# A change to a kernel

A Trainium2 kernel in raw Bass. Each change is traced through the code before it is run; then its result is given, and at the end why.

## The inputs

From the reference program:

~~~python
kernel_name = 'mk_adj_preln_d4_adj_r2_0abb9e'
~~~

The reference program's inputs, by name, type and shape:

~~~text
x: float32 [2048, 128]
adj: float32 [2048, 2048]
L0_gnn_W: float32 [128, 128]
L0_gnn_b: float32 [128]
L1_gnn_W1: float32 [64, 128]
L1_gnn_W2: float32 [64, 64]
L1_gnn_W3: float32 [64, 128]
L1_gnn_U1: float32 [2, 128, 128]
L1_gnn_U2: float32 [2, 128, 128]
L1_gnn_ln_g: float32 [128]
L1_gnn_ln_b: float32 [128]
L2_gnn_W: float32 [128, 128]
L3_gnn_weight: float32 [128, 128]
L3_gnn_bias: float32 [128]
~~~

## The kernel

This version passes the check below. Parts that the changes do not touch are left out, as marked.

~~~python
from contextlib import ExitStack, contextmanager
import numpy as np
import concourse.bass as bass
from concourse import mybir
ALU = mybir.AluOpType
ACT = mybir.ActivationFunctionType
AX = mybir.AxisListType
F32 = mybir.dt.float32
I32 = mybir.dt.int32
U8 = mybir.dt.uint8
P = 128
N = 2048
NT = N // P
DA = 64
BK = 512
G = BK // P
NB = NT // G
# ... lines 18 to 30 left out
UNIT = 2 * P
UNITS = N // UNIT
# ... lines 33 to 40 left out
MAXNORM = float(np.float32(1.0 - 1e-5))
CLIP = float(np.float32(1.0 - 1e-7))
ATANH_MAXNORM = 0.5 * float(np.log((1.0 + MAXNORM) / (1.0 - MAXNORM)))
TINY = 1e-15
W1T, W3T, W2T, U1T, U2T, L2WT, L3WT = 0, 1, 2, 3, 5, 7, 8
B0, LNG, LNB, B3 = 0, 1, 2, 3
class Steps:
    def __init__(self, eng, sem):
        self.eng, self.sem, self.base, self.n = eng, sem, 0, 0
    def put(self, ins):
        ins.then_inc(self.sem, 1)
        self.n += 1
    def wait(self, back=0):
        self.eng.wait_ge(self.sem, self.base + self.n - back)
# ... lines 55 to 61 left out
    def loop(self, i, trips, each):
        at = self.base + self.n
# ... lines 64 to 67 left out
def over(ap, shape):
    return ap.unsqueeze(2).to_broadcast(shape)
def gnn_kernel(nc, x, adj, W0, b0, W1, W2, W3, U1, U2, ln_g, ln_b, L2W, L3W, b3, out):
# ... lines 71 to 77 left out
    with ExitStack() as ctx:
# ... lines 79 to 82 left out
        AT = sb("AT", [P, UNITS, NT, UNIT])
        row = AT[:, :, :, :].rearrange("p u j c -> p (u j c)").rearrange("p (r n) -> p r n", n=N)
        EA = sb("EA", [P, G, N])
# ... lines 86 to 88 left out
        R = sb("R", [P, NT, P])
        XT = sb("XT", [P, N])
        XR = XT[:, :].rearrange("p (t c) -> p t c", c=P)
        keys = K[0:DA, :, :].rearrange("p t c -> p (t c)")
        wide_keys = K[:, :, :].rearrange("p t c -> p (t c)")
        ST = [sb(f"ST{i}", [P, BK]) for i in range(2)]
        T = sb("T", [P, G, P])
        WT = sb("WT", [P, 9, P])
        BC = sb("BC", [P, 4, P])
# ... lines 98 to 118 left out
        M = EA[:, 2, :].rearrange("p (t c) -> p t c", c=P)
        xs = EA[:, 1, 0:BK]
        hs = EA[:, 1, BK:2 * BK]
        U = EA[:, 0, :].rearrange("p (t c) -> p t c", c=P)
# ... lines 123 to 130 left out
        ex = sb("ex", [P, 2, 3 * NT])
        sm = sb("sm", [P, 6, G])
# ... lines 133 to 140 left out
        soft, num, den, pa, pb, ahead, seen8, after, f_old = [se[:, m, :] for m in range(9)]
# ... lines 142 to 165 left out
        hy = EA[:, 1, 2 * BK:2 * BK + 12 * NT].rearrange("p (m t) -> p m t", t=NT)
        sqj = EA[:, 3, 0:BK].rearrange("p (k c) -> p k c", c=P)
        hm = EA[:, 1, 2 * BK + 12 * NT:2 * BK + 13 * NT].bitcast(I32)
        PS = ctx.enter_context(nc.psum_tensor("PS", [P, 8, BK], F32))
        def bank(b):
            return PS[:, b, :]
        def halves(b):
            return PS[:, b, :].rearrange("p (a c) -> p a c", c=UNIT)
        def rows(b):
            return PS[:, b, :].rearrange("p (k c) -> p k c", c=P)
        names = """in_x in_small ident_ok expo_ok wt_t wt_ok nat_sum nat_act at_t at_out pw_in pw_out h_ready h_t h_st
            s_mm s_out nd_ok deg_t deg_s deg_d1 deg_d2 y_ok ps_mm ps_st ps_t ps_u ps_row ps_z z_dma
# ... lines 178 to 180 left out
            mx_mm mx_sb af_in af_out out_ok bc_dma root_ok z_summed h3_sq mx_sq
            sure_steps ksum_ok mean_mm mean_ok lnz_ok gap_ok guess_steps guess_ok
            cs_ok at_saved un_half un_st un_t un_row un_pr un_z th_ok sum_ok roots_ok fin_sq bias_ok h2_t h2_st hw_mm x2_ok zero_ok
            ln_steps ln_sq ln_var ln_pow ln_root ln_y ln_t ln_ts ln_x ln_x2 h2_act diag_ok"""
        (in_x, in_small, ident_ok, expo_ok, wt_t, wt_ok, nat_sum, nat_act, at_t, at_out, pw_in, pw_out,
         h_ready, h_t, h_st, s_mm, s_out, nd_ok, deg_t, deg_s, deg_d1, deg_d2, y_ok, ps_mm, ps_st,
# ... lines 187 to 189 left out
         m_mm, h2_ok, m_st, m_t, xc_ok, xc_t, xc_st, xc_mm, h3_ok, h3_t, h3_st, mx_mm, mx_sb, af_in,
         af_out, out_ok, bc_dma, root_ok, z_summed, h3_sq, mx_sq, sure_steps,
         ksum_ok, mean_mm, mean_ok, lnz_ok, gap_ok, guess_steps, guess_ok,
         cs_ok, at_saved, un_half, un_st, un_t, un_row, un_pr, un_z, th_ok, sum_ok, roots_ok, fin_sq, bias_ok, h2_t, h2_st, hw_mm, x2_ok, zero_ok,
# ... lines 194 to 199 left out
        out_done = [sem(f"out_done{i}") for i in range(2)]
        one_from = {"pe": (s_mm, h_t, ps_t, xc_mm, mx_mm, h3_t),
                    "act": (h_st, s_out, ps_st, mx_sb), "dve": (ps_row,)}
        def start_at_one(eng, name):
            for s in one_from[name]:
# ... lines 205 to 215 stand in the diff
            return (nat_in[t % G], 16 * (NB + 1 + t // G)) if t < RING else (nat_eb[t % G], 16)
        def turned_at(b, h):
            return bank(h if b == 0 else 4 + h)
        def summed_at(b, h):
            return bank(2 + h if b == 0 else 6 + h)
# ... lines 221 to 233 left out
        small = [(W0s, W0), (BC[:, B0, :], b0.unsqueeze(0).to_broadcast([P, P])), (raw[0:DA, 0, :], W1),
# ... lines 235 to 239 left out
        def _(sp):
# ... lines 241 to 244 left out
            for t in range(G, NT):
                done, count = row_sum_done(t - G)
                sp.wait_ge(at_t, 4 * (t - G + 1))
                sp.wait_ge(done, count)
                sp.dma_start(EA[:, t % G, :], adj_tiles[:, t, :]).then_inc(nat_in[t % G], 16)
            sp.wait_ge(deg_s, 1)
            sp.dma_start(deg_dram, ST[1][0:NT, 0:P]).then_inc(deg_d1, 16)
# ... lines 252 to 256 left out
            with sp.Fori(0, UNITS) as u:
                sp.dma_start(keep_at[:, bass.ds(u, 1), :, :], AT[:, bass.ds(u, 1), :, :]).then_inc(at_saved, 16)
# ... lines 259 to 270 left out
            def back(u):
                sp.dma_start(AT[:, u, :, :], keep_at[:, u, :, :]).then_inc(at_back[u // 2], 16)
# ... lines 273 to 279 left out
            for n, src in ((1, ln_g), (2, ln_b), (3, b3)):
                sp.dma_start(BC[:, n, :], src.unsqueeze(0).to_broadcast([P, P])).then_inc(bc_dma, 16)
            sp.wait_ge(kept_ok, 2 * NB - 1)
            for t in range(RING):
                if t >= G:
                    sp.wait_ge(m_mm, t - G + 1)
                natural_load(t)
            sp.wait_ge(kept_ok, 2 * NB)
            for t in range(RING, NT):
# ... lines 289 to 295 stand in the diff
            back(1)
            for b in range(NB):
                sp.wait_ge(out_ok, b + 1)
                sp.dma_start(out_rows[:, b * G:(b + 1) * G, :], kept_pos[b % 2]).then_inc(out_done[b % 2], 16)
            for q in range(2):
                sp.wait_ge(out_done[q], 16 * NB // 2)
        @block.gpsimd
        def _(pool):
# ... lines 304 to 307 left out
            pool.memset(ex[:, 0, :], -0.5).then_inc(expo_ok, 1)
            pool.memset(ex[:, 1, :], 0.5).then_inc(expo_ok, 1)
            pool.wait_ge(ident_ok, 1)
            pool.wait_ge(expo_ok, 2)
            def power(dst, src, e, n, count):
                pool.wait_ge(pw_in, count)
                pool.tensor_tensor(dst, src, ex[:, e, 0:n], ALU.pow).then_inc(pw_out, 1)
            with pool.Fori(0, NB) as i:
                power(sm[:, 3, :], sm[:, 2, :], 0, G, i + 1)
            n = NB
            power(Dn[:, :], rs[:, :], 0, NT, n + 1)
            power(ndr[:, :], nd[:, :], 0, NT, n + 2)
            n += 2
            def keys_zeroed(b, count):
                pool.wait_ge(x1_dma[b], 16)
                if count > 0:
                    pool.wait_ge(zero_ok, count)
# ... lines 325 to 327 left out
            pool.wait_ge(pw_out, n + NB - 1)
# ... lines 329 to 332 left out
            pool.memset(ST[1][DA:P, :], 0.0).then_inc(zero_ok, 1)
            pool.wait_ge(zero_ok, NB)
            power(sm[:, 3, :], sm[:, 2, :], 0, G, n + NB)
            n += NB
            pool.wait_ge(pw_out, n)
            keys_zeroed(NB - 1, NB)
            pool.wait_ge(zero_ok, NB + 1)
            power(esc[:, :], cs[:, :], 1, NT, n + 1)
            n += 1
            for gi in range(STEPS * NB):
# ... lines 343 to 345 left out
                pool.tensor_tensor(sZ[:, gi % 2, :], Z[:, gi % 2, :], ex[:, 1, 0:G], ALU.pow).then_inc(root_ok, 1)
# ... lines 347 to 349 left out
            pool.tensor_tensor(WT[:, U1T, :], ident[:, :], BC[:, LNG, :], ALU.mult).then_inc(diag_ok, 1)
            pool.wait_ge(diag_ok, 1)
            for i, (b, second) in enumerate(LN_ORDER):
                bt = slice(b * G, (b + 1) * G)
                pool.wait_ge(ln_sq, G * (i + 1))
                pool.tensor_scalar(nd[:, bt], nd[:, bt], 1.0 / P, LN_EPS, ALU.mult, ALU.add).then_inc(ln_var, 1)
                pool.wait_ge(ln_var, i + 1)
                pool.tensor_tensor(es[:, bt], nd[:, bt], ex[:, 0, 0:G], ALU.pow).then_inc(ln_pow, 1)
                pool.wait_ge(ln_pow, i + 1)
                pool.tensor_tensor(ri[:, bt], Dn[:, bt], es[:, bt], ALU.mult).then_inc(ln_root, 1)
                pool.wait_ge(ln_root, i + 1)
# ... lines 361 to 379 stand in the diff
                      1, 2 * G, n + 1 + b)
        @block.tensor
        def _(pe):
            def turn(dst, src):
                p = src.shape[0]
                return pe.transpose(dst, src, ident[0:p, 0:p])
            start_at_one(pe, "pe")
            pe.wait_ge(ident_ok, 1)
            with pe.Fori(0, NB) as i:
                for s in range(G):
# ... lines 390 to 403 left out
                    if s == 3:
# ... lines 405 to 407 left out
                        for k in range(4):
                            mm = pe.matmul(bank(1)[:, k * P:(k + 1) * P], ST[0][:, k * P:(k + 1) * P], W0s,
                                           start=True, stop=True)
                        mm.then_inc(s_mm, 1)
# ... lines 412 to 421 left out
            def first_rows(b):
                q = b % 2
                pe.wait_ge(ps_st, 1 + b + 1)
# ... lines 425 to 429 left out
            def unit_sums(u):
# ... lines 431 to 437 left out
                for j in range(NT):
                    if j % HALF == 0:
                        pe.wait_ge(slab_in[j // HALF], 16 * (u + 1))
                    mm = pe.matmul(bank(6)[:, 2 * P:4 * P], left[:, j, :], slab[:, j, :],
                                   start=(j == 0), stop=(j == NT - 1))
                    if j == HALF - 1:
                        mm.then_inc(un_half, 1)
# ... lines 445 to 448 left out
                mm.then_inc(un_half, 1)
            def unit_rows(u):
# ... lines 451 to 459 left out
                for k in range(2):
                    mm = pe.matmul(bank(7)[:, (2 + k) * P:(3 + k) * P], st[:, k * P:(k + 1) * P], WT[:, U1T + p, :],
                                   start=True, stop=True)
                mm.then_inc(un_pr, 1)
# ... lines 464 to 485 left out
            for b in range(NB):
                if b > 1:
                    pe.wait_ge(ps_st, 1 + b - 1)
                for j in range(NT):
                    if b == 0 and j % G == 0:
                        pe.wait_ge(y_ok, j // G + 1)
                    mm = pe.matmul(halves(4 + b % 2), R[:, j, :], AT[:, 2 * b:2 * b + 2, j, :],
# ... lines 493 to 497 left out
                mm.then_inc(ps_mm, 1)
# ... lines 499 to 504 left out
            def queries(step, g):
                src = XT if step == 0 else xaT
# ... lines 507 to 523 left out
            def means(step, g):
# ... lines 525 to 529 left out
                for k in range(G):
                    mm = pe.matmul(bank(6)[:, MEANS + G * (gi % 2) + k:MEANS + G * (gi % 2) + k + 1],
# ... lines 532 to 536 left out
            def logits(step, g, k):
# ... lines 538 to 547 left out
                for n in range(4):
                    mm = pe.matmul(bank(half(gi, k) + n), ST[1][:, k * P:(k + 1) * P],
# ... lines 550 to 558 left out
            def result_turned(step, g, k):
# ... lines 560 to 565 left out
                src = xa_rows[:, G * g + k, :] if step == 0 else T[:, k, :]
                turn(bank(7)[:, 0:P], src).then_inc(ex_turned, 1)
            def projected(step, g, k):
# ... lines 569 to 572 left out
                mm = pe.matmul(bank(7)[:, P:2 * P], ident[:, :], (hr if step == 0 else XR)[:, G * g + k, :],
                               start=False, stop=True)
                mm.then_inc(z_mm, 1)
            def attend(step, g, k, between=None):
# ... lines 577 to 594 left out
                def mults(b):
# ... lines 596 to 599 left out
                    for n in range(4):
                        j = 4 * b + n
                        mm = pe.matmul(bank(6)[:, 0:P], stg[b % 2][:, n * P:(n + 1) * P], left[:, j, :],
# ... lines 603 to 628 left out
            def rows_summed(b, h):
# ... lines 630 to 638 left out
                for k in range(2):
# ... lines 640 to 642 left out
                    mm = pe.matmul(to, ident[:, :], BC[:, LNB, :], start=False, stop=True)
                mm.then_inc(ln_x, 1)
            def multiplied(t):
                here, count = natural_in(t)
# ... lines 647 to 651 left out
                for n in range(4):
                    mm = pe.matmul(bank(n), hr[:, t, :], natural(t)[:, n * BK:(n + 1) * BK],
# ... lines 654 to 765 left out
            for n in range(NB):
                pe.wait_ge(m_st, n + 1)
                pe.wait_ge(h2_st, n + 1)
                for k in range(4):
                    mm = pe.matmul(bank(4 + n)[:, k * P:(k + 1) * P], ST[n % 2][:, k * P:(k + 1) * P],
                                   WT[:, L2WT, :], start=True, stop=True)
                mm.then_inc(m_t, 1)
            def own_part(b):
                for k in range(4):
                    mm = pe.matmul(bank(b)[:, k * P:(k + 1) * P], XT[:, (b * G + k) * P:(b * G + k + 1) * P],
                                   WT[:, L2WT, :], start=True, stop=True)
                mm.then_inc(hw_mm, 1)
            def combined(i, part):
                q = i % 2
                if part == 0:
                    pe.wait_ge(ps_st, 1 + NB + i + 1)
# ... lines 782 to 791 left out
                else:
                    pe.wait_ge(h3_st, 1 + i)
                    pe.wait_ge(mx_sb, 1 + i)
                    for k in range(4):
                        mm = pe.matmul(bank(2)[:, k * P:(k + 1) * P], hs[:, k * P:(k + 1) * P], WT[:, L3WT, :],
                                       start=True, stop=True)
                    mm.then_inc(mx_mm, 1)
            PARTS = {1: 0, 11: 1, 14: 2}
            for i in range(NB):
                b = ORDER[i]
                pe.wait_ge(ps_st, 1 + NB + i - 1)
                pe.wait_ge(at_back[b], 16 if b == NB - 1 else 32)
                for j in range(NT):
                    if i == 0 and j % G == 0:
                        pe.wait_ge(y_ok, NB + 1 + j // G)
                    mm = pe.matmul(halves(4 + i % 2), R[:, j, :], AT[:, 2 * b:2 * b + 2, j, :],
                                   start=(j == 0), stop=(j == NT - 1))
                    if i == 0 and j % G == G - 1:
                        own_part(ORDER[j // G])
                    if i > 0 and j in PARTS:
                        combined(i - 1, PARTS[j])
                mm.then_inc(ps_mm, 1)
            for part in range(3):
                combined(NB - 1, part)
            def last_rows(b):
                q = b % 2
                pe.wait_ge(ps_st, 1 + 2 * NB + b + 1)
                if b > 1:
                    pe.wait_ge(ps_row, 1 + 2 * NB + b - 1)
                    pe.wait_ge(fin_sq, G * (b - 1))
# ... lines 822 to 834 stand in the diff
            last_rows(NB - 1)
        @block.scalar
        def _(act):
            def settle():
                act.sem_inc(act_steps, 1)
            def copy(dst, src):
                return act.activation(dst, src, ACT.Copy)
            start_at_one(act, "act")
            act.preload_act_table_set("natural_log_exp_and_others")
            for dst, src in small:
                act.dma_start(dst, src).then_inc(in_small, 16)
            act.sem_inc(at_out, 4)
            row_junk = ST[1][:, :].bitcast(U8)
            for i in range(NB):
                for s in range(G):
                    t = i * G + s
                    if summed_by_act(t):
                        done, count = row_sum_done(t)
                        act.wait_ge(nat_in[s], 16 * (i + 1))
                        if count > 1:
                            act.wait_ge(done, count - 1)
                        act.activation(row_junk, EA[:, s, :], ACT.Copy, accum_out=nd[:, t:t + 1]).then_inc(done, 1)
                    for b in range(4):
                        act.wait_ge(at_t, 4 * t + b + 1)
                        settle()
                        copy(AT[:, bass.ds(2 * i + s // 2, 1), 4 * b:4 * b + 4, s % 2 * P:s % 2 * P + P]
                             .rearrange("p u j c -> p (u j) c"), rows(4 + b)).then_inc(at_out, 1)
                    if s == 2:
                        act.wait_ge(h_t, 1 + i + 1)
                        act.wait_ge(s_mm, 1 + i)
                        copy(ST[0][:, :], bank(0)).then_inc(h_st, 1)
                    if s == 3:
                        act.wait_ge(s_mm, 1 + i + 1)
                        settle()
                        copy(R[:, blk_tiles(i), :], rows(1)).then_inc(s_out, 1)
            act.wait_ge(wt_t, 1)
            copy(WT[:, 0, 0:DA], bank(4)[:, 0:DA]).then_inc(wt_ok, 1)
            copy(WT[:, 1, 0:DA], bank(4)[:, P:P + DA]).then_inc(wt_ok, 1)
            copy(WT[0:DA, 2, 0:DA], bank(4)[0:DA, 2 * P:2 * P + DA]).then_inc(wt_ok, 1)
            copy(WT[:, 3, :], bank(4)[:, 3 * P:4 * P]).then_inc(wt_ok, 1)
            copy(WT[:, 4:8, :], rows(5)).then_inc(wt_ok, 1)
            copy(WT[:, 8, :], bank(6)[:, 0:P]).then_inc(wt_ok, 1)
            act.wait_ge(deg_t, 1)
            copy(ST[1][0:NT, 0:P], bank(2)[0:NT, 0:P]).then_inc(deg_s, 1)
# ... lines 879 to 884 left out
            def first_out(b):
                act.wait_ge(ps_mm, b + 1)
                act.wait_ge(ps_t, 1 + b - 1)
                copy(ST[b % 2][:, :], bank(4 + b % 2)).then_inc(ps_st, 1)
            def hr_turned(b):
                act.wait_ge(h_t, 1 + NB + b + 1)
                copy(XT[:, b * BK:(b + 1) * BK], bank(b)).then_inc(h_st, 1)
# ... lines 892 to 906 left out
            copy(ST[0][0:DA, :], bank(7)[0:DA, :]).then_inc(t1_out, 1)
# ... lines 908 to 910 left out
            copy(ST[1][0:DA, :], bank(7)[0:DA, :]).then_inc(q_out, 1)
# ... lines 912 to 917 left out
            def queries(step, g):
                gi = NB * step + g
                act.wait_ge(t1_mm, gi + 1)
                copy(ST[0][0:DA, :], bank(7)[0:DA, :]).then_inc(t1_out, 1)
                act.wait_ge(q_mm, gi + 1)
                copy(ST[1][0:DA, :], bank(7)[0:DA, :]).then_inc(q_out, 1)
            def unit_sums(u):
# ... lines 925 to 927 left out
                copy(unit_st[u % 2], bank(6)[:, 2 * P:4 * P]).then_inc(un_st, 1)
            def unit_rows(u):
                p, c = u // UNITS, u % UNITS
                if p == 0:
                    act.wait_ge(un_t, u + 1)
                    for k in range(2):
                        j = 2 * c + k
                        o = act.activation(Xf[:, j, :], bank(6)[:, (2 + k) * P:(3 + k) * P], ACT.Copy,
                                           scale=ri[:, j:j + 1])
                    o.then_inc(un_row, 1)
                act.wait_ge(un_pr, u + 1)
                for k in range(2):
                    j = 2 * c + k
                    o = act.activation((R if p == 0 else XR)[:, j, :], bank(7)[:, (2 + k) * P:(3 + k) * P], ACT.Copy,
                                       scale=ri[:, j:j + 1])
# ... lines 943 to 946 left out
            def exponential(step, g, k):
# ... lines 948 to 956 left out
                act.activation(E[:, k, :], PS[:, b:b + 4, :].rearrange("p a b -> p (a b)"), ACT.Exp,
                               bias=negmax[:, g % 2, k:k + 1],
                               accum_out=Z[:, g % 2, k:k + 1]).then_inc(exp_ok, 1)
                if k == G - 1:
                    act.wait_ge(exp_ok, G * gi + G)
                    act.activation(lnz, Z[:, g % 2, :], ACT.Ln, scale=1.0 / N).then_inc(lnz_ok, 1)
            def guess(step, g):
                gi = NB * step + g
                act.wait_ge(gap_ok, gi + 1)
                act.activation(width, gap, ACT.Ln, scale=2.0).then_inc(guess_steps, 1)
                act.wait_ge(guess_steps, 2 * gi + 1)
                act.activation(width, width, ACT.Exp, scale=0.5).then_inc(guess_steps, 1)
# ... lines 969 to 985 left out
            def attend(step, g, k, between=None):
                gi = NB * step + g
                def result_out(k):
                    c = G * gi + k
                    act.wait_ge(ex_turned, c + 1)
                    dst = xaT[:, (G * g + k) * P:(G * g + k + 1) * P] if step == 0 else xa2T[:, k * P:(k + 1) * P]
# ... lines 992 to 1000 left out
                for b in range(4):
# ... lines 1002 to 1005 left out
                    copy(stg[b % 2], bank(4 + b % 2)).then_inc(e_copied, 1)
# ... lines 1007 to 1011 left out
                dst = xa_rows[:, G * g + k, :] if step == 0 else T[:, k, :]
                act.activation(dst, bank(6)[:, 0:P], ACT.Copy, scale=rS[:, g % 2, k:k + 1]).then_inc(ex_ok, 1)
# ... lines 1014 to 1016 left out
            def squared_rows(b, src):
                bt = slice(b * G, (b + 1) * G)
# ... lines 1019 to 1034 left out
            def turned_out(b, h):
# ... lines 1036 to 1038 left out
                copy(ST[0][:, 2 * h * P:2 * (h + 1) * P], turned_at(b, h)[:, 0:2 * P]).then_inc(ln_ts, 1)
# ... lines 1040 to 1136 left out
            for b in range(NB):
                act.wait_ge(h2_t, b + 1)
                copy(XT[:, b * BK:(b + 1) * BK], bank(4 + b)).then_inc(h2_st, 1)
            for n in range(NB):
                act.wait_ge(m_mm, NT)
# ... lines 1142 to 1149 stand in the diff
                    act.wait_ge(h3_t, 1 + c + 1)
                    act.wait_ge(mx_mm, 1 + c)
                    copy(hs, bank(1)).then_inc(h3_st, 1)
                    for k in range(G):
# ... lines 1154 to 1159 stand in the diff
                    copy(ST[i % 2][:, :], bank(4 + i % 2)).then_inc(ps_st, 1)
                if i > 0:
                    act.wait_ge(mx_mm, 1 + c + 1)
                    act.wait_ge(h3_sq, (c + 1) * G)
                    for k in range(G):
                        act.activation(sqj[:, k, :], rows(2)[:, k, :], ACT.Square,
# ... lines 1166 to 1192 stand in the diff
            v = Steps(dve, dve_steps)
            GP = [P, G, P]
            def tt(o, x0, x1, op):
                return dve.tensor_tensor(o, x0, x1, op)
            def ts(o, x0, s1, op1, s2=None, op2=None):
                return dve.tensor_scalar(o, x0, s1, s2, op1, op2) if op2 is not None else \
                    dve.tensor_scalar(o, x0, s1, None, op1)
            def stt(o, x0, s, op0, x1, op1, **k):
                return dve.scalar_tensor_tensor(out=o, in0=x0, scalar=s, in1=x1, op0=op0, op1=op1, **k)
            def total(o, x0, op=ALU.add):
                return dve.tensor_reduce(o, x0, AX.X, op)
            def squares(c, sq):
                for k in range(G):
                    v.put(stt(sq[:, k, :], c[:, k, :], 1.0, ALU.mult, c[:, k, :], ALU.mult,
                              accum_out=sm[:, 0, k:k + 1]))
                v.wait()
                ts(sm[:, 2, :], sm[:, 0, :], 1.0 / P, ALU.mult, LN_EPS, ALU.add).then_inc(pw_in, 1)
            def scaled(dst, c, count):
                dve.wait_ge(pw_out, count)
                for k in range(G):
                    v.put(ts(dst[:, k, :], c[:, k, :], sm[:, 3, k:k + 1], ALU.mult, 0.0, ALU.max))
                v.wait()
                dve.sem_inc(h_ready, 1)
# ... lines 1216 to 1237 left out
            for done, count in (row_sum_done(NT - 2), row_sum_done(NT - 1)):
                dve.wait_ge(done, count)
            dve.sem_inc(nd_ok, 1)
            v(ts(rs[:, :], nd[:, :], 1.0, ALU.add))
            dve.sem_inc(pw_in, 2)
            v(dve.reciprocal(ri[:, :], rs[:, :]))
            n = NB + 2
            dve.wait_ge(pw_out, n - 1)
            dve.wait_ge(s_out, 1 + NB)
            for b in range(NB):
                Rb = R[:, b * G:(b + 1) * G, :]
                tt(Rb, Rb, over(Dn[:, b * G:(b + 1) * G], GP), ALU.mult).then_inc(y_ok, 1)
            dve.wait_ge(s_mm, 1 + NB)
            dve.wait_ge(y_ok, NB)
# ... lines 1252 to 1268 left out
            for b in range(NB):
# ... lines 1270 to 1274 left out
                v.wait()
                dve.sem_inc(ps_row, 1)
# ... lines 1277 to 1279 left out
                v.wait()
                dve.sem_inc(x1_ok, 1)
# ... lines 1282 to 1287 left out
            def edge_degrees():
# ... lines 1289 to 1291 left out
                dve.sem_inc(cs_ok, 1)
                tt(cs[:, :], cs[:, :], es[:, :], ALU.mult).then_inc(pw_in, 1)
# ... lines 1294 to 1372 left out
            class Dyn:
# ... lines 1374 to 1376 left out
                def put(self, ins):
                    ins.then_inc(self.sem, 1)
                    self.n += 1
                def wait(self, back=0):
                    dve.wait_ge(self.sem, self.at + (self.n - back))
# ... lines 1382 to 1613 left out
            def group(E, gi, left):
# ... lines 1615 to 1627 left out
                for k in range(G):
# ... lines 1629 to 1631 left out
                    v.wait()
# ... lines 1633 to 1640 left out
                    if k == 2 and left > 0:
                        guess_first(gi + 1)
                        dve.sem_inc(th_ok, 1)
                if left > 1:
                    logit_mean(gi + 2)
                v.wait()
                v.put(total(seen8, tops[0][:, :, TOP - 1:SETS * TOP:TOP], ALU.max))
                for m in range(WINDOW // TOP):
                    if m > 0:
# ... lines 1650 to 1652 left out
                        v.wait()
                    for k in range(G):
                        v.put(dve.max(L[:, k, m * TOP:(m + 1) * TOP], tops[m % 2][:, k, :]))
                    v.wait()
                crossing_checked(q)
                doubtful()
                if left > 0:
                    surplus_below(nq, gi + 1, 0)
                    first_step(nq)
                    dve.sem_inc(th_ok, 1)
# ... lines 1663 to 1667 left out
                with dve.If(dve.snap(more[0])):
                    v.wait()
# ... lines 1670 to 1676 left out
                v.wait()
                v(ts(Sk[:, :], Sk[:, :], 1e-12, ALU.max))
                dve.reciprocal(rS[:, gi % 2, :], Sk[:, :]).then_inc(kept_ok, 1)
                if left > 0:
# ... lines 1681 to 1683 left out
                    v.wait()
# ... lines 1685 to 1704 left out
            def mean_of():
                v.wait()
                v(ts(sm[:, 1, :], sm[:, 0, :], 1.0 / P, ALU.mult))
            def squared(x0, scratch, q):
# ... lines 1709 to 1711 left out
                v.wait()
                v(ts(sm[:, 2 + 2 * q, :], sm[:, 0, :], 1.0 / P, ALU.mult, LN_EPS, ALU.add))
                dve.sem_inc(pw_in, 1)
# ... lines 1715 to 1721 left out
            def norm_c(b):
                dve.wait_ge(pw_out, n + 1)
                for t in range(b * G, (b + 1) * G):
                    v.put(stt(R[:, t, :], R[:, t, :], sm[:, 3, t % G:t % G + 1], ALU.mult, BC[:, LNG, :], ALU.mult))
                v.wait()
# ... lines 1727 to 1730 left out
                v(tt(hr[:, tiles(b), :], K[:, tiles(b), :], over(sm[:, 1, :], GP), ALU.subtract))
                squared(hr[:, tiles(b), :], sq[1], 1)
            def norm_d(b):
                dve.wait_ge(pw_out, n + 2)
                for t in range(b * G, (b + 1) * G):
                    v.put(ts(hr[:, t, :], hr[:, t, :], sm[:, 5, t % G:t % G + 1], ALU.mult, 0.0, ALU.max))
                v.wait()
                dve.sem_inc(h2_ok, 1)
# ... lines 1739 to 1742 left out
            for b in range(NB):
                dve.wait_ge(m_t, b + 1)
                v(tt(R[:, tiles(b), :], rows(4 + b), over(esc[:, tiles(b)], GP), ALU.mult))
                dve.sem_inc(y_ok, 1)
            for i in range(NB):
                b = ORDER[i]
                dve.wait_ge(hw_mm, i + 1)
                v(stt(K[:, tiles(b), :], rows(b), 1.0 / 9.0, ALU.mult, K[:, tiles(b), :], ALU.add))
                dve.sem_inc(x2_ok, 1)
            Ub = U[:, 0:G, :]
            v(tt(Ub[:, 0, :], BC[:, B3, :], BC[:, B3, :], ALU.mult))
            v(total(mxv[:, 0:1], Ub[:, 0, :]))
            v(dve.tensor_copy(hy[:, 2, :], mxv[:, 0:1].to_broadcast([P, NT])))
            dve.sem_inc(bias_ok, 1)
            mb = es
# ... lines 1758 to 1764 stand in the diff
                for k in range(G):
                    t = b * G + k
                    v.put(stt(K[:, t, :], rows(6)[:, k, :], ndr[:, t:t + 1], ALU.mult, K[:, t, :], ALU.add,
                              accum_out=sm[:, 0, k:k + 1]))
                mean_of()
                dve.sem_inc(ps_row, 1)
# ... lines 1771 to 1773 left out
                v(tt(h3[:, :, :], K[:, tiles(b), :], over(sm[:, 1, :], GP), ALU.subtract))
                squared(h3, Ub, 0)
                dve.wait_ge(pw_out, n + 1 + i)
                for k in range(G):
                    v.put(ts(h3[:, k, :], h3[:, k, :], sm[:, 3, k:k + 1], ALU.mult, 0.0, ALU.max))
                v.wait()
                dve.sem_inc(h3_ok, 1)
                if i > 0:
# ... lines 1782 to 1861 stand in the diff
                r = kept_pos[q]
                dve.wait_ge(ps_t, 1 + 2 * NB + b + 1)
                if b > 1:
                    dve.wait_ge(out_done[q], 16 * (b // 2))
                v(ts(r, rows(6 + q), 0.0, ALU.max))
                dve.sem_inc(ps_row, 1)
                for k in range(G):
                    v.put(stt(Ub[:, k, :], r[:, k, :], 1.0, ALU.mult, r[:, k, :], ALU.mult,
                              accum_out=sm[:, 1, k:k + 1]))
                v.wait()
                dve.sem_inc(pw_in, 1)
                dve.wait_ge(pw_out, n + 1 + b)
                v(ts(sm[:, 2:4, :], sm[:, 2:4, :], TINY, ALU.max))
                v.put(ts(sm[:, 4, :], sm[:, 2, :], ATANH_MAXNORM, ALU.min))
                v(dve.reciprocal(sm[:, 2, :], sm[:, 2, :]))
                v(tt(sm[:, 2, :], sm[:, 2, :], sm[:, 4, :], ALU.mult))
                v(tt(sm[:, 4, :], sm[:, 2, :], sm[:, 3, :], ALU.mult))
                v(ts(sm[:, 4, :], sm[:, 4, :], TINY, ALU.max))
# ... lines 1880 to 1886 stand in the diff
                    v.put(stt(r[:, k, :], r[:, k, :], sm[:, 2, k:k + 1], ALU.mult, K[:, b * G + k, :], ALU.add))
                v.wait()
                dve.sem_inc(out_ok, 1)
_INS = ['x', 'adj', 'L0_gnn_W', 'L0_gnn_b', 'L1_gnn_W1', 'L1_gnn_W2', 'L1_gnn_W3', 'L1_gnn_U1', 'L1_gnn_U2',
        'L1_gnn_ln_g', 'L1_gnn_ln_b', 'L2_gnn_W', 'L3_gnn_weight', 'L3_gnn_bias']
# ... lines 1892 to 1906 left out
~~~

## The check

Each version is built for the chip and then run in the instruction-level simulator with its race detector on. The run must end, and the outputs must be finite and agree with the reference within bounds. A version can fail by a data race, a semaphore race, a deadlock, NaN or inf, wrong values, a read of memory that it has not written, or a refusal by the build. The simulator fills memory that was never written with NaN and refuses most reads of bytes that still belong to an earlier tile.

## Change 1, to the kernel above

~~~diff
--- before.py
+++ after.py
@@ -205,11 +205,14 @@
                 eng.sem_inc(s, 1)
         BOTH = (0, NB)
         MEANS = P
-        LN_ROOTS = 3 * NB + 5
+        LN_ROOTS = 3 * NB + 6
         AHEAD_BLOCKS = NB - 1
         RING = G * AHEAD_BLOCKS
         LN_ORDER = ((0, 0), (0, 1), (1, 0), (1, 1), (2, 0), (2, 1))
-        ORDER = (1, 2, 3, 0)
+        ORDER = (2, 3, 1, 0)
+        FRONT = (NT // 2, NT)
+        REAR = (0, NT // 2)
+        FINAL = (4, 5, 0, 3)
         def natural(t):
             return EA[:, t % G, :] if t < RING else EB[:, t % G, :]
         def natural_in(t):
@@ -289,7 +292,7 @@
                 natural_load(t)
             back(5)
             sp.wait_ge(z_ok, 2 * NT)
-            for u in (3, 2, 4, 6):
+            for u in (4, 6, 3, 2):
                 back(u)
             sp.wait_ge(m_mm, NT)
             back(0)
@@ -361,19 +364,29 @@
             for q in range(2):
                 power(sm[:, 3 + 2 * q, :], sm[:, 2 + 2 * q, :], 0, G, n + 1 + q)
             n += 2
-            with pool.Fori(0, NB) as i:
-                power(sm[:, 3, :], sm[:, 2, :], 0, G, n + 1 + i)
-            n += NB
-            pool.wait_ge(bias_ok, 1)
-            pool.tensor_tensor(hy[:, 5, :], hy[:, 2, :], ex[:, 1, 0:NT], ALU.pow).then_inc(roots_ok, 1)
-            for c0, c1, done in ((G, NT, NT - G), (0, G, NT)):
+            def roots(cols, done):
+                c0, c1 = cols
                 pool.wait_ge(h3_sq, done)
                 pool.wait_ge(mx_sq, done)
                 pool.tensor_tensor(hy[:, 3:5, c0:c1], hy[:, 0:2, c0:c1],
-                                   ex[:, 1, 0:2 * (c1 - c0)].rearrange("p (a b) -> p a b", a=2), ALU.pow)\
-                    .then_inc(roots_ok, 1)
-            power(hy[:, 3, :], hy[:, 0, :], 1, NT, n + 1)
-            n += 1
+                                   ex[:, 1, 0:NT].rearrange("p (a b) -> p a b", a=2), ALU.pow).then_inc(roots_ok, 1)
+            def inner_root(cols, count):
+                power(hy[:, 3, cols[0]:cols[1]], hy[:, 0, cols[0]:cols[1]], 1, NT // 2, count)
+            for i in range(NB - 1):
+                power(sm[:, 3, :], sm[:, 2, :], 0, G, n + 1 + i)
+            pool.wait_ge(bias_ok, 1)
+            pool.tensor_tensor(hy[:, 5, :], hy[:, 2, :], ex[:, 1, 0:NT], ALU.pow).then_inc(roots_ok, 1)
+            pool.wait_ge(roots_ok, 1)
+            roots(FRONT, NT // 2)
+            pool.wait_ge(roots_ok, 2)
+            power(sm[:, 3, :], sm[:, 2, :], 0, G, n + NB)
+            n += NB
+            inner_root(FRONT, n + 1)
+            pool.wait_ge(pw_out, n + 1)
+            roots(REAR, NT)
+            pool.wait_ge(roots_ok, 3)
+            inner_root(REAR, n + 2)
+            n += 2
             for b in range(NB):
                 pool.wait_ge(fin_sq, G * (b + 1))
                 power(sm[:, 2:4, :].rearrange("p a b -> p (a b)"), sm[:, 0:2, :].rearrange("p a b -> p (a b)"),
@@ -822,13 +835,19 @@
                 for k in range(4):
                     tr = turn(bank(6 + q)[:, k * P:(k + 1) * P], ST[q][:, k * P:(k + 1) * P])
                 tr.then_inc(ps_t, 1)
+            pe.wait_ge(ps_st, 1 + 2 * NB)
             for b in range(NB):
-                pe.wait_ge(ps_st, 1 + 2 * NB + b - 1)
-                for j in range(NT):
-                    if j % G == 0:
-                        pe.wait_ge(y_ok, 2 * NB + 1 + j // G)
-                    mm = pe.matmul(halves(4 + b % 2), XR[:, j, :], AT[:, 2 * b:2 * b + 2, j, :],
-                                   start=(j == 0), stop=(j == NT - 1))
+                for j in range(*FRONT):
+                    if b == 0 and j % G == 0:
+                        pe.wait_ge(y_ok, 2 * NB + 1 + (j - FRONT[0]) // G)
+                    pe.matmul(halves(FINAL[b]), XR[:, j, :], AT[:, 2 * b:2 * b + 2, j, :],
+                              start=(j == FRONT[0]), stop=False)
+            for b in range(NB):
+                for j in range(*REAR):
+                    if b == 0:
+                        pe.wait_ge(y_ok, 3 * NB - (0 if j < G else 1))
+                    mm = pe.matmul(halves(FINAL[b]), XR[:, j, :], AT[:, 2 * b:2 * b + 2, j, :],
+                                   start=False, stop=(j == REAR[1] - 1))
                     if b > 0 and j == 3:
                         last_rows(b - 1)
                 mm.then_inc(ps_mm, 1)
@@ -1142,8 +1161,20 @@
                 if n > 1:
                     act.wait_ge(m_t, n - 1)
                 copy(ST[n % 2][:, :], bank(n)).then_inc(m_st, 1)
+            def function(dst, src, f, n, **k):
+                act.wait_ge(af_in, n)
+                act.activation(dst, src, f, **k).then_inc(af_out, 1)
+            def logs(cols, n):
+                at = slice(*cols)
+                function(hy[:, 8, at], hy[:, 7, at], ACT.Ln, n, bias=1.0)
+                function(hy[:, 9, at], hy[:, 7, at], ACT.Ln, n, scale=-1.0, bias=1.0)
+            def tanhs(cols, n):
+                at = slice(*cols)
+                function(hy[:, 9:11, at], hy[:, 7:9, at], ACT.Tanh, n)
             act.wait_ge(m_t, NB)
             for i in range(NB + 1):
+                if i == NB - 1:
+                    logs(FRONT, 1)
                 if i > 0:
                     c = i - 1
                     b = ORDER[c]
@@ -1154,6 +1185,8 @@
                         act.activation(sqj[:, k, :], h3_rows[c % 2][:, k, :], ACT.Square,
                                        accum_out=hy[:, 0, b * G + k:b * G + k + 1])\
                            .then_inc(h3_sq, 1)
+                if i == NB - 1:
+                    tanhs(FRONT, 2)
                 if i < NB:
                     act.wait_ge(ps_mm, NB + i + 1)
                     act.wait_ge(ps_t, 1 + NB + i - 1)
@@ -1166,27 +1199,22 @@
                                        accum_out=hy[:, 1, b * G + k:b * G + k + 1]).then_inc(mx_sq, 1)
                     copy(M[:, b * G:(b + 1) * G, :], rows(2)).then_inc(mx_sb, 1)
                     act.wait_ge(mx_sq, (c + 1) * G)
-            def function(dst, src, f, n, **k):
-                act.wait_ge(af_in, n)
-                act.activation(dst, src, f, **k).then_inc(af_out, 1)
-            def logs(n):
-                function(hy[:, 8, :], hy[:, 7, :], ACT.Ln, n, bias=1.0)
-                function(hy[:, 9, :], hy[:, 7, :], ACT.Ln, n, scale=-1.0, bias=1.0)
-            logs(1)
-            function(hy[:, 9:11, :], hy[:, 7:9, :], ACT.Tanh, 2)
-            logs(3)
+            logs(FRONT, 3)
+            logs(REAR, 4)
+            tanhs(REAR, 5)
+            logs(REAR, 6)
             for b in range(NB):
                 q = b % 2
                 act.wait_ge(ps_mm, 2 * NB + b + 1)
                 act.wait_ge(ps_t, 1 + 2 * NB + b - 1)
-                copy(ST[q][:, :], bank(4 + q)).then_inc(ps_st, 1)
+                copy(ST[q][:, :], bank(FINAL[b])).then_inc(ps_st, 1)
                 act.wait_ge(ps_row, 1 + 2 * NB + b + 1)
                 if b > 0:
                     act.wait_ge(pw_out, LN_ROOTS + 1 + b)
                 for k in range(G):
                     act.activation(sqj[:, k, :], rows(6 + q)[:, k, :], ACT.Square,
                                    accum_out=sm[:, 0, k:k + 1]).then_inc(fin_sq, 1)
-                function(sm[:, 5, :], sm[:, 4, :], ACT.Tanh, 4 + b)
+                function(sm[:, 5, :], sm[:, 4, :], ACT.Tanh, 7 + b)
                 act.wait_ge(fin_sq, G * (b + 1))
         @block.vector
         def _(dve):
@@ -1758,7 +1786,92 @@
             def with_bias(b):
                 v(tt(Ub, M[:, tiles(b), :], BC[:, B3, :].unsqueeze(1).to_broadcast(GP), ALU.mult))
                 v(total(mb[:, tiles(b)], Ub))
+            def h_(cols, m, k=None):
+                return hy[:, m, cols[0]:cols[1]] if k is None else hy[:, m:k, cols[0]:cols[1]]
+            def artanh(cols, outs, between):
+                def h(m):
+                    return h_(cols, m)
+                mask = hm[:, cols[0]:cols[1]]
+                dve.sem_inc(af_in, 1)
+                v(tt(h(10), h(7), h(7), ALU.mult))
+                v(ts(h(11), h(10), 1.0 / 11, ALU.mult))
+                for c in (9, 7, 5, 3):
+                    v(stt(h(11), h(11), 1.0 / c, ALU.add, h(10), ALU.mult))
+                v.put(ts(mask, h(7), 0.25, ALU.is_ge))
+                v(stt(h(11), h(11), 1.0, ALU.add, h(7), ALU.mult))
+                between()
+                dve.wait_ge(af_out, outs)
+                v(tt(h(8), h(8), h(9), ALU.subtract))
+                v(ts(h(8), h(8), 0.5, ALU.mult))
+                v(dve.copy_predicated(h(11), mask, h(8)))
+            def hyper_first(cols, roots, outs):
+                def h(m, k=None):
+                    return h_(cols, m, k)
+                def inverses():
+                    for m in range(3):
+                        v.put(dve.reciprocal(h(m), h(3 + m)))
+                    if cols == REAR:
+                        dve.wait_ge(mx_sb, 1 + NB)
+                        with_bias(ORDER[NB - 1])
+                    v.wait()
+                dve.wait_ge(roots_ok, roots)
+                v(ts(h(3, 6), h(3, 6), TINY, ALU.max))
+                v(ts(h(7), h(3), CLIP, ALU.min))
+                artanh(cols, outs + 2, inverses)
+                v.put(dve.tensor_copy(h(8), h(5)))
+                v(tt(h(7), h(11), h(4), ALU.mult))
+                v(tt(h(7), h(7), h(0), ALU.mult))
+                dve.sem_inc(af_in, 1)
+            def hyper_second(cols, outs, count):
+                def h(m, k=None):
+                    return h_(cols, m, k)
+                dve.wait_ge(af_out, outs + 3)
+                v(ts(h(9, 11), h(9, 11), MAXNORM, ALU.min))
+                v.put(tt(h(7), h(1), h(9), ALU.mult))
+                v.put(tt(h(8), h(2), h(10), ALU.mult))
+                v.wait()
+                v.put(tt(h(0, 2), h(9, 11), h(9, 11), ALU.mult))
+                v(tt(h(2), mb[:, cols[0]:cols[1]], h(7), ALU.mult))
+                v(tt(h(2), h(2), h(8), ALU.mult))
+                v.put(tt(h(5), h(0), h(1), ALU.mult))
+                v(ts(h(3), h(2), 2.0, ALU.mult, 1.0, ALU.add))
+                v.put(ts(h(6), h(0), -1.0, ALU.mult, 1.0, ALU.add))
+                v.put(tt(h(4), h(3), h(1), ALU.add))
+                v(tt(h(5), h(5), h(3), ALU.add))
+                v(ts(h(5), h(5), TINY, ALU.max))
+                v(dve.reciprocal(h(5), h(5)))
+                v.put(tt(h(4), h(4), h(5), ALU.mult))
+                v(tt(h(6), h(6), h(5), ALU.mult))
+                v.put(tt(h(9), h(4), h(0), ALU.mult))
+                v.put(tt(h(10), h(6), h(2), ALU.mult))
+                v.put(tt(h(11), h(6), h(1), ALU.mult))
+                v.wait()
+                v.put(stt(h(9), h(10), 2.0, ALU.mult, h(9), ALU.add))
+                v(tt(h(11), h(11), h(6), ALU.mult))
+                v(tt(h(9), h(9), h(4), ALU.mult))
+                v(tt(h(9), h(9), h(11), ALU.add))
+                v(ts(h(0), h(9), 0.0, ALU.max))
+                dve.sem_inc(pw_in, 1)
+                v.put(tt(h(4), h(4), h(7), ALU.mult))
+                v(tt(h(6), h(6), h(8), ALU.mult))
+                dve.wait_ge(pw_out, count)
+                v(ts(h(3), h(3), TINY, ALU.max))
+                v(ts(h(7), h(3), MAXNORM, ALU.min))
+                artanh(cols, outs + 5, lambda: v(dve.reciprocal(h(0), h(3))))
+                v(tt(h(11), h(11), h(0), ALU.mult))
+                v.put(tt(h(4), h(4), h(11), ALU.mult))
+                v(tt(h(6), h(6), h(11), ALU.mult))
+            b3_all = BC[:, B3, :].unsqueeze(1).to_broadcast(GP)
+            def tangents(b):
+                bt = slice(b * G, (b + 1) * G)
+                v(tt(Ub, b3_all, over(hy[:, 6, bt], GP), ALU.mult))
+                for t in range(b * G, (b + 1) * G):
+                    v.put(stt(XR[:, t, :], M[:, t, :], hy[:, 4, t:t + 1], ALU.mult, Ub[:, t % G, :], ALU.add))
+                v.wait()
+                dve.sem_inc(y_ok, 1)
             for i in range(NB):
+                if i == NB - 1:
+                    hyper_first(FRONT, 2, 0)
                 b = ORDER[i]
                 h3 = h3_rows[i % 2]
                 dve.wait_ge(ps_t, 1 + NB + i + 1)
@@ -1782,80 +1895,14 @@
                     dve.wait_ge(mx_sb, 1 + i)
                     with_bias(ORDER[i - 1])
             n += NB
-            ALL = [P, NT, P]
-            def h_(m, k=None):
-                return hy[:, m, :] if k is None else hy[:, m:k, :]
-            def artanh(outs, between):
-                dve.sem_inc(af_in, 1)
-                v(tt(h_(10), h_(7), h_(7), ALU.mult))
-                v(ts(h_(11), h_(10), 1.0 / 11, ALU.mult))
-                for c in (9, 7, 5, 3):
-                    v(stt(h_(11), h_(11), 1.0 / c, ALU.add, h_(10), ALU.mult))
-                v.put(ts(hm[:, :], h_(7), 0.25, ALU.is_ge))
-                v(stt(h_(11), h_(11), 1.0, ALU.add, h_(7), ALU.mult))
-                between()
-                dve.wait_ge(af_out, outs)
-                v(tt(h_(8), h_(8), h_(9), ALU.subtract))
-                v(ts(h_(8), h_(8), 0.5, ALU.mult))
-                v(dve.copy_predicated(h_(11), hm[:, :], h_(8)))
-            def inverses():
-                for m in range(3):
-                    v.put(dve.reciprocal(h_(m), h_(3 + m)))
-                dve.wait_ge(mx_sb, 1 + NB)
-                with_bias(ORDER[NB - 1])
-            dve.wait_ge(roots_ok, 3)
-            v(ts(h_(3, 6), h_(3, 6), TINY, ALU.max))
-            v(ts(h_(7), h_(3), CLIP, ALU.min))
-            artanh(2, inverses)
-            v.put(dve.tensor_copy(h_(8), h_(5)))
-            v(tt(h_(7), h_(11), h_(4), ALU.mult))
-            v(tt(h_(7), h_(7), h_(0), ALU.mult))
-            dve.sem_inc(af_in, 1)
-            dve.wait_ge(af_out, 3)
-            v(ts(h_(9, 11), h_(9, 11), MAXNORM, ALU.min))
-            v.put(tt(h_(7), h_(1), h_(9), ALU.mult))
-            v.put(tt(h_(8), h_(2), h_(10), ALU.mult))
-            v.wait()
-            v.put(tt(h_(0, 2), h_(9, 11), h_(9, 11), ALU.mult))
-            v(tt(h_(2), mb[:, :], h_(7), ALU.mult))
-            v(tt(h_(2), h_(2), h_(8), ALU.mult))
-            v.put(tt(h_(5), h_(0), h_(1), ALU.mult))
-            v(ts(h_(3), h_(2), 2.0, ALU.mult, 1.0, ALU.add))
-            v.put(ts(h_(6), h_(0), -1.0, ALU.mult, 1.0, ALU.add))
-            v.put(tt(h_(4), h_(3), h_(1), ALU.add))
-            v(tt(h_(5), h_(5), h_(3), ALU.add))
-            v(ts(h_(5), h_(5), TINY, ALU.max))
-            v(dve.reciprocal(h_(5), h_(5)))
-            v.put(tt(h_(4), h_(4), h_(5), ALU.mult))
-            v(tt(h_(6), h_(6), h_(5), ALU.mult))
-            v.put(tt(h_(9), h_(4), h_(0), ALU.mult))
-            v.put(tt(h_(10), h_(6), h_(2), ALU.mult))
-            v.put(tt(h_(11), h_(6), h_(1), ALU.mult))
-            v.wait()
-            v.put(stt(h_(9), h_(10), 2.0, ALU.mult, h_(9), ALU.add))
-            v(tt(h_(11), h_(11), h_(6), ALU.mult))
-            v(tt(h_(9), h_(9), h_(4), ALU.mult))
-            v(tt(h_(9), h_(9), h_(11), ALU.add))
-            v(ts(h_(0), h_(9), 0.0, ALU.max))
-            dve.sem_inc(pw_in, 1)
-            n += 1
-            v.put(tt(h_(4), h_(4), h_(7), ALU.mult))
-            v(tt(h_(6), h_(6), h_(8), ALU.mult))
-            dve.wait_ge(pw_out, n)
-            v(ts(h_(3), h_(3), TINY, ALU.max))
-            v(ts(h_(7), h_(3), MAXNORM, ALU.min))
-            artanh(5, lambda: v(dve.reciprocal(h_(0), h_(3))))
-            v(tt(h_(11), h_(11), h_(0), ALU.mult))
-            v.put(tt(h_(4), h_(4), h_(11), ALU.mult))
-            v(tt(h_(6), h_(6), h_(11), ALU.mult))
-            b3_all = BC[:, B3, :].unsqueeze(1).to_broadcast(GP)
-            for b in range(NB):
-                bt = slice(b * G, (b + 1) * G)
-                v(tt(U[:, bt, :], b3_all, over(hy[:, 6, bt], GP), ALU.mult))
-                for t in range(b * G, (b + 1) * G):
-                    v.put(stt(XR[:, t, :], M[:, t, :], hy[:, 4, t:t + 1], ALU.mult, U[:, t, :], ALU.add))
-                v.wait()
-                dve.sem_inc(y_ok, 1)
+            hyper_second(FRONT, 0, n + 1)
+            tangents(2)
+            tangents(3)
+            hyper_first(REAR, 3, 5)
+            hyper_second(REAR, 5, n + 2)
+            n += 2
+            tangents(1)
+            tangents(0)
             v.wait()
             for b in range(NB):
                 q = b % 2
@@ -1880,7 +1927,7 @@
                 dve.sem_inc(af_in, 1)
                 v(dve.reciprocal(sm[:, 3, :], sm[:, 4, :]))
                 v(tt(sm[:, 2, :], sm[:, 2, :], sm[:, 3, :], ALU.mult))
-                dve.wait_ge(af_out, 6 + b)
+                dve.wait_ge(af_out, 11 + b)
                 v(ts(sm[:, 5, :], sm[:, 5, :], MAXNORM, ALU.min))
                 v(tt(sm[:, 2, :], sm[:, 2, :], sm[:, 5, :], ALU.mult))
                 for k in range(G):
~~~

### Trace

1. Hunks in order.
 - Constants: `LN_ROOTS` 17 to 18, `ORDER` (1,2,3,0) to (2,3,1,0), `FRONT`=(8,16), `REAR`=(0,8), `FINAL`=(4,5,0,3).
 - SP: order of `back(u)`, `at_back`.
 - Pool: `power`, `roots`, `inner_root`; `pw_in/pw_out/roots_ok/h3_sq/mx_sq`; `hy` rows 0, 1, 3, 4.
 - PE: last product as two passes over banks 4, 5, 0, 3; `y_ok`, `ps_st`, `ps_mm`.
 - ACT: `logs`/`tanhs` moved partly into the block loop; `af_in/af_out`; final copy from `bank(FINAL[b])`.
 - DVE: `hyper_first/second`, `tangents`, in halves; the final wait becomes `af_out` 11+b.

2. `ORDER` and the returned units. PE waits `at_back[b]` for 16 if b is 3, else 32. Block 2 first needs units 5 and 4: `back(5)` is earlier and 4 is in the reordered loop. Block 3 needs 16 from unit 6, block 1 units 3 and 2, block 0 units 0 and 1. All sit in SP program order and none waits on a PE block. The loop behind `z_ok` keeps the same set, so no unit returns earlier than before in terms of its guard.

3. Does `own_part(2)` at i=0, j=3 overwrite a bank still being read? PE has passed `m_st` n+1 for n=0..3, so ACT has copied banks 0..3. DVE reads `rows(b)` at `hw_mm` i+1 with the same `ORDER`. Banks 1 and 2 are reused by `combined` for `h3` and `mx`. The printed `h3_ok` increment follows all four `x2` updates on DVE, each drained by `v`. The `mx` product needs `h3_st`, which ACT gives after `h3_t`. The exact `h3_ok` wait stands in left-out lines, but `h3` itself cannot be turned before it.

4. Columns of `FRONT`. ACT writes `hy[:, 0, b*G+k]` for c=0 (block 2, columns 8..11) and c=1 (block 3, 12..15). So `h3_sq` 8 and `mx_sq` 8 mean exactly columns 8..15. `roots(FRONT, 8)` waits for both. The operand `ex[:, 1, 0:NT]` as (2,8) matches `hy[:, 3:5, 8:16]`. REAR waits for 16, columns 0..7.

5. Pool counts. Base n is 13 (4+2+4+1+2). Three norm powers 14, 15, 16; bias root `roots_ok`=1; FRONT 2; fourth power 17; n=17; inner FRONT 18; REAR root 3; inner REAR 19; n=19; finals 20+b. DVE increments `pw_in` at i=0,1,2,3, then in `hyper_second(FRONT)`, then REAR, then finals: the same order. DVE waits n+1+i = 14..17, then n+1=18, n+2=19, then 20+b. ACT for b>0 waits `LN_ROOTS + 1 + b` = 19+b; final power b-1 gives 19+b. This agrees.

6. `af` counts. DVE: FRONT 1, 2, 3; REAR 4, 5, 6; finals 7+b. ACT order: `logs(FRONT,1)` gives `af_out` 2, `tanhs(FRONT,2)` 3, `logs(FRONT,3)` 5, `logs(REAR,4)` 7, `tanhs(REAR,5)` 8, `logs(REAR,6)` 10, finals 11+b. DVE waits 2, 3, 5 with outs=0, and 7, 8, 10 with outs=5, then 11+b. All agree.

7. Does the insertion at i=3 make a cycle?
 - ACT at i=3 first waits `af_in` 1. DVE gives it after its i=2 body and `roots_ok` 2.
 - The i=2 body needs `ps_t` 1+4+3, i.e. `combined(2,0)` at PE i=3, j=1. PE i=3 needs `ps_st` 7 (ACT i=1), and that part needs `ps_st` 8 (ACT i=2). Both precede the block.
 - The i=2 body also needs `mx_sb` 3, given at ACT i=2, c=1, from `combined(1,2)` at PE i=2, j=14.
 - Pool reaches FRONT after three powers, the third fed by DVE i=2. `mx_sq` 8 is from ACT i=2. No edge returns to ACT i=3.

8. Next, `tanhs(FRONT,2)` sits after c=2's squares and before the `ps_st` copy for i=3. Could DVE need that copy? `hyper_first(FRONT)` waits only `roots_ok` 2 and `af_out` 2, both already available; its `inverses` skips the `mx_sb` wait because `cols` is not REAR. So `af_in` 2 comes. PE `combined(2,2)` needs `h3_st` 3, given before `tanhs`. DVE i=3 then needs `combined(3,0)`, fed by the copy after `tanhs`. Pool's fourth power waits `roots_ok` 2 and its own `pw_in`, which DVE gives in its i=3 body. The chain ends.

9. `hyper_second(FRONT)` waits `pw_out` 18; Pool does inner FRONT before `roots(REAR)`, so it does not need c=3 first. `af_in` 3 is met after ACT's i=4 trip. That trip needs PE `combined(3,1)` and (3,2), which need DVE's `h3_ok` at i=3, already given. REAR's `mx_sb` 1+NB is ACT i=4, also before `logs(REAR,4)`. No cycle.

10. Do the halves of `hy` race? ACT writes `hy[:,0..1, 4..7]` and `[0..3]` during c=2, 3 while DVE writes columns 8..15 and Pool row 3 columns 8..15. The bytes are disjoint. Row 2 is read in full by the bias root, before `roots_ok` 1, so the FRONT reciprocal into row 2 follows it. Row 8 is rewritten by `tensor_copy` and drained by `v` before `af_in`; ACT rewrites 8 and 9 only on the next `af_in`. The mask slices are disjoint. In row 3 front, Pool writes after `pw_in`, when DVE's reads of row 3 have been drained.

11. `mb` and M. `with_bias(ORDER[0])` runs at i=1 and `ORDER[1]` at i=2: blocks 2 and 3 before FRONT reads `mb`. Block 1 runs at i=3, block 0 in REAR's `inverses`. `tangents(2)` and `(3)` read M copied at `mx_sb` 2 and 3, which DVE waited for. `Ub` is reused only after `v.wait()`, on one engine. XR is XT: its last printed readers before `tangents`, `own_part`, ended by `hw_mm` 4, awaited by DVE. The definition of `h3_rows` is left out, so any aliasing with XT is not visible.

12. Final product. `y_ok` goes 9 (block 2), 10 (3), 11 (1), 12 (0). PE: j=8 waits 9, j=12 waits 10; rear j=0 waits 12, j=4 waits 11. Each XR tile read is written first.

13. Banks. Four groups stay open at once: does one `start` clear another? FINAL gives four different banks, and the Trainium skill's PSUM page says `first_mm` clears bits over the output's own 2 KiB bank only. Start is at j=8, rear is all start=False, stop at j=7. Banks 4 and 5 are free after `ps_st` 9. Banks 0 and 3 were last read, in the printed lines, by DVE's `x2` step, before `y_ok` 9. ACT's late reads use banks 1 and 2, DVE's use 6; none is in FINAL.

14. The removed `ps_st` wait per b guarded reuse of banks 4 and 5; nothing is reused now. `last_rows(b-1)` at rear j=3 waits `ps_st` 9+b, fed by ACT's copy after `ps_mm` 8+b, which PE gave at the end of rear b-1. The `ps_mm` increment on the last matmul covers the front ones, since the tensor engine page says matmuls complete in program order.

15. Operands: [P,8] and [P,2,8] slices for DVE, ACT and Pool in SBUF, starting at partition 0; Pool touches no PSUM. `inverses` and `h` resolve as closures; `function` is defined before the loop. Ln and Tanh alternate once more, and the skill says the back end places a table load before every activation that needs one.

16. No printed line fails. The riskiest new accesses are the open groups in banks 0 and 3, closed by `pe.wait_ge(y_ok, 2 * NB + 1 + (j - FRONT[0]) // G)`, and the early ACT waits at i=3, closed by `hyper_first` needing only `roots_ok` 2 and the logs. The residue is aliasing in left-out lines. The forecast is a pass.

Verdict before the run: it passes the check (chance of passing: 86 in 100).

### Result

The version passed the check. It also gave the right result on a Trainium2 chip.

## Why change 1 passed

A near version failed with a data race:

~~~text
RaceCondition: Single-core race (core 0)
READ(sm) without proper synchronization with prior op WRITE(sm) which is Activation instruction #724, but this READ is only synchronized with Activation instructions through #723.
Prior Instruction I-5158 : ACT Activation wait:S[af_in]>=7 out=[dt.float32@sm_set+20:[[24, 128], [1, 4]]] in=[dt.float32@sm_set+16:[[24, 128], [1, 4]], 0, 1, 0] func=ActivationFunctionType.Tanh  update:S[af_out]++1
[cut]
~~~

From that version to this one:

~~~diff
--- before.py
+++ after.py
@@ -1928,5 +1928,5 @@
                 v(dve.reciprocal(sm[:, 3, :], sm[:, 4, :]))
                 v(tt(sm[:, 2, :], sm[:, 2, :], sm[:, 3, :], ALU.mult))
-                dve.wait_ge(af_out, 6 + b)
+                dve.wait_ge(af_out, 11 + b)
                 v(ts(sm[:, 5, :], sm[:, 5, :], MAXNORM, ALU.min))
                 v(tt(sm[:, 2, :], sm[:, 2, :], sm[:, 5, :], ALU.mult))
~~~

The easiest place to break was the count on `af_out`. The change splits the hyperbolic step into two halves, so ACT now raises `af_out` to 10 before the final blocks: `logs(FRONT, 1)` 2, `tanhs(FRONT, 2)` 3, `logs(FRONT, 3)` 5, `logs(REAR, 4)` 7, `tanhs(REAR, 5)` 8, `logs(REAR, 6)` 10. The final tanh of block b is increment 11+b, and `dve.wait_ge(af_out, 11 + b)` matches it.

The near version kept the old `6 + b`, which is 6 to 9. DVE had already waited for 10 in the rear `artanh`, so that wait ordered nothing. The message names the write: ACT I-5158, waiting `af_in` >= 7 (block 0), reading `sm` at +16 and writing at +20, which are rows 4 and 5. The reader is not named. It is likely `v(ts(sm[:, 5, :], sm[:, 5, :], MAXNORM, ALU.min))`. DVE was synchronized through Activation #723, one short of #724.

The rule comes from the code's counts and the message: a wait on a cumulative semaphore that one engine's instructions raise by 1 each, such as `af_out`, covers a producer that increments it only if it names at least the value that the producer's own increment brings. ACT's `af_in` argument, `7 + b`, agrees with DVE's six earlier increments.

The trace in hindsight. Step 6 decided it: it counted ACT's increments to 10 and matched 11+b on DVE, exactly the line on which the near version failed. Step 3 left the `h3_ok` wait to unprinted lines, and step 11 left the definition of `h3_rows` open. The pass shows no race or wrong value from either in the simulator, and the separate chip run gave the right result. The cycle doubts of steps 7 to 9, the bank doubt of step 13 and the `pw_out` counts of step 5 came out as traced.

To carry over. When a change adds increments to a cumulative semaphore ahead of an existing consumer, recount every later wait on it: a stale lower value does not hang, it can pass early and leave the read unordered.
